# A complete hand-synchronised kernel: alignment attention, then three masked attention layers, on two interleaved batch chains with split-precision weights

A Trainium2 kernel in raw Bass, reviewed for correctness before it was run.

## The reference

~~~python
import numpy as np
import jax
import jax.numpy as jnp
def _softmax(x, axis=-1):
    return jax.nn.softmax(x, axis=axis)
def _gelu(x):
    return jax.nn.gelu(x, approximate=True)
def _silu(x):
    return jax.nn.silu(x)
def _sigmoid(x):
    return jax.nn.sigmoid(x)
def _layernorm(x, axis=-1, eps=1e-05):
    m = jnp.mean(x, axis=axis, keepdims=True)
    v = jnp.var(x, axis=axis, keepdims=True)
    return (x - m) / jnp.sqrt(v + eps)
def _scatter_add(tgt, idx, src, axis=0):
    return tgt.at[idx].add(src)
def _segment_sum(src, seg, n):
    return jax.ops.segment_sum(src, seg, n)
kernel_name = 'mk_xattn_seq_d2_seqx_r4_2eff22'
def setup_inputs(seed: int=0):
    np.random.seed(seed)
    _w = jnp.asarray
    def _rec_inputs():
        import jax
        import jax.numpy as jnp
        _rk = jax.random.key(seed)
        x = -1.528e-05 + 0.9999 * jax.random.normal(jax.random.fold_in(_rk, 1), (64, 256, 256), jnp.float32)
        _lenS = 256 - jax.random.randint(jax.random.fold_in(_rk, 7), (64,), 0, max(1, 256 // 4) + 1, jnp.int32)
        _lenS2 = 77 - jax.random.randint(jax.random.fold_in(_rk, 8), (64,), 0, max(1, 77 // 4) + 1, jnp.int32)
        _ctx_1024P = jax.random.normal(jax.random.fold_in(_rk, 11), (64, 16, 256), jnp.float32)
        _ctx_1024c = jax.random.dirichlet(jax.random.fold_in(_rk, 511), 0.3 * jnp.ones((16,), jnp.float32), (64, 77))
        _ctx_1024t = jnp.einsum('bsk,bkd->bsd', _ctx_1024c, _ctx_1024P)
        _ctx_1024t = _ctx_1024t * jax.lax.rsqrt(jnp.mean(jnp.square(_ctx_1024t)) + 1e-12) * 0.953939
        ctx_1024 = -0.000520686 + 1.00062 * (_ctx_1024t + 0.3 * jax.random.normal(jax.random.fold_in(_rk, 611), (64, 77, 256), jnp.float32))
        return (x, ctx_1024)
    x, ctx_1024 = _rec_inputs()
    def _L0_xattn_setup():
        import jax, jax.numpy as jnp
        import numpy as np
        HIDDEN_NUMS = 128
        key = jax.random.key(seed)
        k1, k2, k3 = jax.random.split(key, 3)
        B, S, T, H2 = (32, 256, 64, 2 * HIDDEN_NUMS)
        target_hidden_states = jax.random.normal(k1, (B, T, H2), dtype=jnp.float32)
        hidden_states = jax.random.normal(k2, (B, S, H2), dtype=jnp.float32)
        trans_W = jax.random.uniform(k3, (4 * HIDDEN_NUMS, H2), dtype=jnp.float32, minval=-0.01, maxval=0.01)
        trans_b = jnp.zeros((H2,), dtype=jnp.float32)
        return {'target_hidden_states': target_hidden_states, 'hidden_states': hidden_states, 'trans_W': trans_W, 'trans_b': trans_b}
    _L0_xattn_all = _L0_xattn_setup()
    _L0_xattn_in = {k: v for k, v in _L0_xattn_all.items() if k in ('trans_W', 'trans_b')}
    del _L0_xattn_all
    def _L1_xattn_setup():
        import jax, jax.numpy as jnp
        import numpy as np
        NEG = -4294967295.0
        EPS = 1e-08
        H = 4
        L = 3
        def _layer_norm(x, g, b):
            mean = jnp.mean(x, axis=-1, keepdims=True)
            std = jnp.std(x, axis=-1, keepdims=True, ddof=1)
            return g * (x - mean) / (std + EPS) + b
        def _mha_layer(q, k, v, Wq, bq, Wk, bk, Wv, bv, gamma, beta):
            B, Sq, d = q.shape
            Sk = k.shape[1]
            dh = d // H
            Q = jax.nn.relu(q @ Wq + bq)
            K = jax.nn.relu(k @ Wk + bk)
            V = jax.nn.relu(v @ Wv + bv)
            Qh = Q.reshape(B, Sq, H, dh).transpose(2, 0, 1, 3)
            Kh = K.reshape(B, Sk, H, dh).transpose(2, 0, 1, 3)
            Vh = V.reshape(B, Sk, H, dh).transpose(2, 0, 1, 3)
            scores = jnp.einsum('hbqd,hbkd->hbqk', Qh, Kh) / jnp.sqrt(jnp.float32(dh))
            key_mask = jnp.sign(jnp.abs(jnp.sum(k, axis=-1)))
            scores = jnp.where(key_mask[None, :, None, :] == 0.0, NEG, scores)
            attn = jax.nn.softmax(scores, axis=-1)
            query_mask = jnp.sign(jnp.abs(jnp.sum(q, axis=-1)))
            attn = attn * query_mask[None, :, :, None]
            out = jnp.einsum('hbqk,hbkd->hbqd', attn, Vh)
            out = out.transpose(1, 2, 0, 3).reshape(B, Sq, d)
            out = out + q
            return _layer_norm(out, gamma, beta)
        key = jax.random.key(seed)
        ks = jax.random.split(key, 8)
        B, S, d = (2, 512, 256)
        inp = {'queries': jax.random.normal(ks[0], (B, S, d), jnp.float32), 'keys': jax.random.normal(ks[1], (B, S, d), jnp.float32), 'values': jax.random.normal(ks[2], (B, S, d), jnp.float32), 'Wq': jax.random.normal(ks[3], (L, d, d), jnp.float32) * 0.02, 'bq': jnp.zeros((L, d), jnp.float32), 'Wk': jax.random.normal(ks[4], (L, d, d), jnp.float32) * 0.02, 'bk': jnp.zeros((L, d), jnp.float32), 'Wv': jax.random.normal(ks[5], (L, d, d), jnp.float32) * 0.02, 'bv': jnp.zeros((L, d), jnp.float32), 'gamma': jnp.ones((L, d), jnp.float32), 'beta': jnp.zeros((L, d), jnp.float32), 'Wff': jax.random.normal(ks[6], (L, d, d), jnp.float32) * 0.02, 'bff': jnp.zeros((L, d), jnp.float32)}
        return inp
    _L1_xattn_all = _L1_xattn_setup()
    _L1_xattn_in = {k: v for k, v in _L1_xattn_all.items() if k in ('Wq', 'bq', 'Wk', 'bk', 'Wv', 'bv', 'gamma', 'beta', 'Wff', 'bff')}
    del _L1_xattn_all
    return {'x': x, 'ctx_1024': ctx_1024, 'L0_xattn_trans_W': _L0_xattn_in['trans_W'], 'L0_xattn_trans_b': _L0_xattn_in['trans_b'], 'L1_xattn_Wq': _L1_xattn_in['Wq'], 'L1_xattn_bq': _L1_xattn_in['bq'], 'L1_xattn_Wk': _L1_xattn_in['Wk'], 'L1_xattn_bk': _L1_xattn_in['bk'], 'L1_xattn_Wv': _L1_xattn_in['Wv'], 'L1_xattn_bv': _L1_xattn_in['bv'], 'L1_xattn_gamma': _L1_xattn_in['gamma'], 'L1_xattn_beta': _L1_xattn_in['beta'], 'L1_xattn_Wff': _L1_xattn_in['Wff'], 'L1_xattn_bff': _L1_xattn_in['bff']}
def reference(x, ctx_1024, L0_xattn_trans_W, L0_xattn_trans_b, L1_xattn_Wq, L1_xattn_bq, L1_xattn_Wk, L1_xattn_bk, L1_xattn_Wv, L1_xattn_bv, L1_xattn_gamma, L1_xattn_beta, L1_xattn_Wff, L1_xattn_bff):
    import jax
    import jax.numpy as jnp
    def _L0_xattn_ref(target_hidden_states, hidden_states, trans_W, trans_b):
        import jax, jax.numpy as jnp
        import numpy as np
        HIDDEN_NUMS = 128
        scores = jnp.einsum('bsd,btd->bst', hidden_states, target_hidden_states)
        attn = jax.nn.softmax(scores, axis=-1)
        ti = jnp.einsum('bst,btd->bsd', attn, target_hidden_states)
        cat = jnp.concatenate([hidden_states, ti], axis=-1)
        hi_new = jnp.tanh(jnp.einsum('bsf,fd->bsd', cat, trans_W) + trans_b)
        return hi_new + hidden_states
    def _L1_xattn_ref(queries, keys, values, Wq, bq, Wk, bk, Wv, bv, gamma, beta, Wff, bff):
        import jax, jax.numpy as jnp
        import numpy as np
        NEG = -4294967295.0
        EPS = 1e-08
        H = 4
        L = 3
        def _layer_norm(x, g, b):
            mean = jnp.mean(x, axis=-1, keepdims=True)
            std = jnp.std(x, axis=-1, keepdims=True, ddof=1)
            return g * (x - mean) / (std + EPS) + b
        def _mha_layer(q, k, v, Wq, bq, Wk, bk, Wv, bv, gamma, beta):
            B, Sq, d = q.shape
            Sk = k.shape[1]
            dh = d // H
            Q = jax.nn.relu(q @ Wq + bq)
            K = jax.nn.relu(k @ Wk + bk)
            V = jax.nn.relu(v @ Wv + bv)
            Qh = Q.reshape(B, Sq, H, dh).transpose(2, 0, 1, 3)
            Kh = K.reshape(B, Sk, H, dh).transpose(2, 0, 1, 3)
            Vh = V.reshape(B, Sk, H, dh).transpose(2, 0, 1, 3)
            scores = jnp.einsum('hbqd,hbkd->hbqk', Qh, Kh) / jnp.sqrt(jnp.float32(dh))
            key_mask = jnp.sign(jnp.abs(jnp.sum(k, axis=-1)))
            scores = jnp.where(key_mask[None, :, None, :] == 0.0, NEG, scores)
            attn = jax.nn.softmax(scores, axis=-1)
            query_mask = jnp.sign(jnp.abs(jnp.sum(q, axis=-1)))
            attn = attn * query_mask[None, :, :, None]
            out = jnp.einsum('hbqk,hbkd->hbqd', attn, Vh)
            out = out.transpose(1, 2, 0, 3).reshape(B, Sq, d)
            out = out + q
            return _layer_norm(out, gamma, beta)
        q, k, v = (queries, keys, values)
        enc = q
        for i in range(L):
            enc = _mha_layer(q, k, v, Wq[i], bq[i], Wk[i], bk[i], Wv[i], bv[i], gamma[i], beta[i])
            enc = jax.nn.leaky_relu(enc @ Wff[i] + bff[i], negative_slope=0.2) + enc
            q, k, v = (enc, enc, enc)
        return enc
    x = _L0_xattn_ref(ctx_1024, x, L0_xattn_trans_W, L0_xattn_trans_b)
    x = _L1_xattn_ref(x, ctx_1024, ctx_1024, L1_xattn_Wq, L1_xattn_bq, L1_xattn_Wk, L1_xattn_bk, L1_xattn_Wv, L1_xattn_bv, L1_xattn_gamma, L1_xattn_beta, L1_xattn_Wff, L1_xattn_bff)
    return x
_drawn_inputs = setup_inputs
def setup_inputs(seed=0):
    import zlib
    import numpy as np
    out = dict(_drawn_inputs(seed))
    spreads = {'L0_xattn_trans_b': (0.0, 0.1),
     'L1_xattn_bq': (0.0, 0.8),
     'L1_xattn_bk': (0.0, 0.8),
     'L1_xattn_bv': (0.0, 0.1),
     'L1_xattn_gamma': (1.0, 0.2),
     'L1_xattn_beta': (0.0, 0.1),
     'L1_xattn_bff': (0.0, 0.1)}
    factors = {'L1_xattn_Wq': 8.0, 'L1_xattn_Wk': 8.0}
    for name, (base, spread) in spreads.items():
        noise = np.random.default_rng([zlib.crc32(name.encode()), seed]).standard_normal(out[name].shape)
        drawn = base * np.exp(spread * noise) if base else spread * noise
        out[name] = jnp.asarray(drawn.astype(out[name].dtype))
    for name, factor in factors.items():
        out[name] = (out[name] * factor).astype(out[name].dtype)
    return out
~~~

## The kernel

A first version; none has passed the check yet.

The kernel keeps all weights resident in SBUF as float32r high and low parts and runs each projection except layer 0's K projection (plain fp32, from `wk0`) as three float32r matmuls, so that results stay close to fp32. Batches are processed in pairs. Each chain owns four PSUM banks, and the two chains run half a schedule apart so that every engine has other work while one chain waits. The key mask is folded into K, into V and into an extra column of V, which also yields the softmax denominator. Explicit semaphores order every producer and consumer, and loads and stores are issued from the sync engine.

~~~python
from contextlib import ExitStack
import numpy as np
import concourse.bass as bass
from concourse import mybir
ALU = mybir.AluOpType
ACT = mybir.ActivationFunctionType
AX = mybir.AxisListType
F32 = mybir.dt.float32
F32R = mybir.dt.float32r
BF16 = mybir.dt.bfloat16
P = 128
LAYERS = 3
HEADS = 4
EPS = 1e-8
LEAK = 0.2
COL_BQ, COL_BK, COL_GAMMA, COL_BETA, COL_BFF, COL_BT = 0, 1, 2, 3, 4, 5
HEAD_OF_SLOT = [0, 2, 1, 3]
ISSUE_ORDER = [0, 2, 1, 3]
def build_program(nc, x_t, ctx_t, ctx_n, w_align, w_qkvf, columns, bv_row, identity, out_t):
    batches, D, S = x_t.shape
    T_CTX = ctx_n.shape[1]
    DT = D // P
    ST = S // P
    DH = D // HEADS
    ROUNDS = batches // 2
    CTX_PAD = T_CTX + T_CTX % 2
    VH = DH + 1
    assert D == 2 * P and S == 2 * P and DH == 64 and batches % 2 == 0 and T_CTX < P
    CHAINS = range(2)
    with ExitStack() as ctx:
        def sb(name, shape, dt=F32):
            return ctx.enter_context(nc.sbuf_tensor(name, shape, dt))
        def sb2(name, shape, dt=F32):
            return [sb(f"{name}_{c}", shape, dt) for c in "ab"]
        def sem(name):
            return ctx.enter_context(nc.semaphore(name))
        def sem2(name):
            return [sem(f"{name}_{c}") for c in "ab"]
        stage_w = sb("stage_w", [P, 2, 4, D])
        wa_hi = sb("wa_hi", [P, 2 * DT, D], F32R)
        wa_lo = sb("wa_lo", [P, 2 * DT, D], F32R)
        w_hi = sb("w_hi", [P, LAYERS, 4, DT, D], F32R)
        w_lo = sb("w_lo", [P, LAYERS, 4, DT, D], F32R)
        wk0 = sb("wk0", [P, DT, D])
        cols = sb("cols", [P, 6, LAYERS, DT])
        bq_scaled = sb("bq_scaled", [P, LAYERS, DT])
        ident = sb("ident", [P, P])
        ident_bf = sb("ident_bf", [P, P], BF16)
        ones_f = sb("ones_f", [P, P])
        ones_r = sb("ones_r", [P, P], F32R)
        half = sb("half", [P, ST])
        bv = sb("bv", [P, LAYERS, D])
        bv_hi = sb("bv_hi", [P, LAYERS, D], F32R)
        bv_split = sb("bv_split", [P, LAYERS, D], F32R)
        xt = sb2("xt", [P, DT, S])
        xt_hi = sb2("xt_hi", [P, DT, S], F32R)
        xt_lo = sb2("xt_lo", [P, DT, S], F32R)
        ct = sb2("ct", [P, DT, CTX_PAD])
        ct_hi = sb2("ct_hi", [P, DT, CTX_PAD], F32R)
        ct_lo = sb2("ct_lo", [P, DT, CTX_PAD], F32R)
        cn = sb2("cn", [P, D])
        c_sum = sb2("c_sum", [P, 1])
        c_keep = sb2("c_keep", [P, 1])
        align_nmax = sb2("align_nmax", [P, ST])
        align_sum = sb2("align_sum", [P, ST])
        align_rsum = sb2("align_rsum", [P, ST])
        align_e = sb2("align_e", [P, ST, T_CTX])
        align_p = sb2("align_p", [P, ST, T_CTX])
        align_pt = sb2("align_pt", [P, S])
        cw = sb2("cw", [P, D])
        th = sb2("th", [P, DT, S])
        enc_t = sb2("enc_t", [P, DT, S])
        enc_hi = sb2("enc_hi", [P, DT, S], F32R)
        enc_lo = sb2("enc_lo", [P, DT, S], F32R)
        enc_n = sb2("enc_n", [P, ST, D])
        enc_sum = sb2("enc_sum", [P, ST])
        keep_q = sb2("keep_q", [P, ST])
        keep_k = sb2("keep_k", [P, ST])
        keep_bf = sb2("keep_bf", [P, ST], BF16)
        keep_row = sb2("keep_row", [P, S])
        any_keep = sb2("any_keep", [P, 1])
        none_keep = sb2("none_keep", [P, 1])
        keep_v = sb2("keep_v", [P, ST])
        qt = sb2("qt", [P, DT, S])
        kt_raw = sb2("kt_raw", [P, DT, S])
        kt = sb2("kt", [P, DT, S])
        v = sb2("v", [P, ST, HEADS, VH])
        nmax = sb2("nmax", [P, ST, HEADS])
        prob = sb2("prob", [P, ST, HEADS, S])
        prob_t = sb2("prob_t", [P, HEADS, ST, S])
        rsum = sb2("rsum", [P, ST, HEADS])
        rscale = sb2("rscale", [P, ST, HEADS])
        att = sb2("att", [P, ST, D])
        res = sb2("res", [P, ST, D])
        bn = sb2("bn", [P, ST, 6])
        mv = sb2("mv", [P, ST, 2])
        var = sb2("var", [P, ST])
        std = sb2("std", [P, ST])
        std_eps = sb2("std_eps", [P, ST])
        rstd = sb2("rstd", [P, ST])
        z = sb2("z", [P, ST, D])
        ln_t = sb2("ln_t", [P, DT, S])
        ln_hi = sb2("ln_hi", [P, DT, S], F32R)
        ln_lo = sb2("ln_lo", [P, DT, S], F32R)
        ff = sb2("ff", [P, DT, S])
        ffl = sb2("ffl", [P, DT, S])
        ps = [ctx.enter_context(nc.psum_tensor(f"ps_{c}", [P, 4, 512], F32)) for c in "ab"]
        const_in = sem("const_in")
        w_in = sem("w_in")
        wk0_in = sem("wk0_in")
        w_split = sem("w_split")
        const_rd = sem("const_rd")
        bias_rd = sem("bias_rd")
        pad_rd = sem("pad_rd")
        batch_in = sem2("batch_in")
        out_sent = sem2("out_sent")
        al_sc_mm, al_cw_mm, al_pt_mm, al_x_mm = (sem2(s) for s in ("al_sc_mm", "al_cw_mm", "al_pt_mm", "al_x_mm"))
        nat_mm, q_mm, k_mm, row_mm, v_mm = (sem2(s) for s in ("nat_mm", "q_mm", "k_mm", "row_mm", "v_mm"))
        sc_mm, pt_mm, av_mm, zt_mm, ff_mm = (sem2(s) for s in ("sc_mm", "pt_mm", "av_mm", "zt_mm", "ff_mm"))
        al_e_rd, cw_rd, th_rd = (sem2(s) for s in ("al_e_rd", "cw_rd", "th_rd"))
        nat_rd, q_rd, kraw_rd, v_rd, p_rd = (sem2(s) for s in ("nat_rd", "q_rd", "kraw_rd", "v_rd", "p_rd"))
        pta_rd, lnt_rd, u_rd = (sem2(s) for s in ("pta_rd", "lnt_rd", "u_rd"))
        x_split, ct_split, csum_rd, ckeep_rd = (sem2(s) for s in ("x_split", "ct_split", "csum_rd", "ckeep_rd"))
        al_max_rd, al_rs_rd, al_p_rd, al_pt_rd = (sem2(s) for s in ("al_max_rd", "al_rs_rd", "al_p_rd", "al_pt_rd"))
        keepq_rd, keepk_rd, row_rd, any_rd, none_rd = (sem2(s) for s in ("keepq_rd", "keepk_rd", "row_rd", "any_rd", "none_rd"))
        keepv_rd, vcol_rd, max_rd, ptd_rd = (sem2(s) for s in ("keepv_rd", "vcol_rd", "max_rd", "ptd_rd"))
        rsum_rd, rscale_rd, att_rd, res_rd, bn_rd = (sem2(s) for s in ("rsum_rd", "rscale_rd", "att_rd", "res_rd", "bn_rd"))
        mv_rd, var_rd, stde_rd, rstd_rd, z_rd = (sem2(s) for s in ("mv_rd", "var_rd", "stde_rd", "rstd_rd", "z_rd"))
        lnhi_rd, ffl_rd, enc_rd, enchi_rd, final_rd = (sem2(s) for s in ("lnhi_rd", "ffl_rd", "enc_rd", "enchi_rd", "final_rd"))
        k_rd, std_rd, lnlo_rd, enclo_rd = (sem2(s) for s in ("k_rd", "std_rd", "lnlo_rd", "enclo_rd"))
        def nth(it, l, j=1, per=1):
            return it * (LAYERS * per) + (l * per + j)
        def key_blocks(l):
            return [(0, T_CTX)] if l == 0 else [(s * P, P) for s in range(ST)]
        def bank2(c, b):
            return ps[c][:, b].rearrange("p (m s) -> p m s", m=2)
        STEPS = [("align_scores", 0), ("align_turn", 0), ("align_out", 0)]
        for l in range(LAYERS):
            STEPS += [(s, l) for s in ("natural", "project", "scores", "turn", "mix", "norm", "feed")]
        LAG = len(STEPS) // 2
        def run_steps(engine_fori, do):
            def chain_round(it, last):
                for n in range(len(STEPS)):
                    a = n + LAG
                    if a < len(STEPS):
                        do(STEPS[a][0], 0, it, STEPS[a][1])
                    elif not last:
                        do(STEPS[a - len(STEPS)][0], 0, it + 1, STEPS[a - len(STEPS)][1])
                    do(STEPS[n][0], 1, it, STEPS[n][1])
            for n in range(LAG):
                do(STEPS[n][0], 0, 0, STEPS[n][1])
            with engine_fori(0, ROUNDS - 1) as it:
                chain_round(it, False)
            chain_round(ROUNDS - 1, True)
        block = ctx.enter_context(nc.Block())
        W_LOADS = 1 + LAYERS
        @block.sync
        def _(sp):
            def load(c, b):
                sp.dma_start(xt[c][:], x_t[b].rearrange("(k p) s -> p k s", p=P)).then_inc(batch_in[c], 16)
                sp.dma_start(ct[c][:, :, 0:T_CTX], ctx_t[b].rearrange("(k p) s -> p k s", p=P)).then_inc(batch_in[c], 16)
                sp.dma_start(cn[c][0:T_CTX, :], ctx_n[b]).then_inc(batch_in[c], 16)
            sp.dma_start(cols[:], columns).then_inc(const_in, 16)
            sp.dma_start(ident[:], identity).then_inc(const_in, 16)
            sp.dma_start(bv[0:1], bv_row).then_inc(const_in, 16)
            sp.dma_start(bv[32:33], bv_row).then_inc(const_in, 16)
            sp.dma_start(stage_w[:, 0], w_align.rearrange("(k p) n -> p k n", p=P)).then_inc(w_in, 16)
            for c in CHAINS:
                load(c, c)
            n = 1
            for l in range(LAYERS):
                for pair in range(2):
                    if n >= 2:
                        sp.wait_ge(w_split, 2 * (n - 1))
                    sp.dma_start(stage_w[:, n % 2].rearrange("p (w k) n -> p w k n", w=2),
                                 w_qkvf[l, 2 * pair:2 * pair + 2].rearrange("w (k p) n -> p w k n", p=P)).then_inc(w_in, 16)
                    n += 1
            sp.dma_start(wk0[:], w_qkvf[0, 1].rearrange("(k p) n -> p k n", p=P)).then_inc(wk0_in, 16)
            def next_batch(c, it):
                sp.wait_ge(enc_rd[c], nth(it, 0))
                sp.wait_ge(k_mm[c], nth(it, 0))
                sp.wait_ge(v_mm[c], nth(it, 0))
                load(c, (it + 1) * 2 + c)
            def store(c, it):
                sp.wait_ge(final_rd[c], it + 1)
                sp.dma_start(out_t[it * 2 + c].rearrange("(k p) s -> p k s", p=P), enc_t[c][:]).then_inc(out_sent[c], 16)
            with sp.Fori(0, ROUNDS - 1) as it:
                for c in CHAINS:
                    next_batch(c, it)
                    store(c, it)
            for c in CHAINS:
                store(c, ROUNDS - 1)
            for c in CHAINS:
                sp.wait_ge(out_sent[c], 16 * ROUNDS)
        @block.tensor
        def _(pe):
            def three(out, a_hi, a_lo, b_hi, b_lo, first, last):
                pe.matmul(out, a_hi, b_hi, start=first, stop=False)
                pe.matmul(out, a_hi, b_lo, start=False, stop=False)
                return pe.matmul(out, a_lo, b_hi, start=False, stop=last)
            def project(out, l, w, hi, lo):
                for m in range(DT):
                    for k in range(DT):
                        mm = three(out[:, m, :], w_hi[:, l, w, k, m * P:(m + 1) * P], w_lo[:, l, w, k, m * P:(m + 1) * P],
                                   hi[:, k, :], lo[:, k, :], k == 0, k == DT - 1)
                return mm
            def align_scores(c, it, l):
                pe.wait_ge(batch_in[c], it * 48 + 48)
                pe.wait_ge(u_rd[c], nth(it, 0, 0))
                for s in range(ST):
                    for k in range(DT):
                        mm = pe.matmul(ps[c][:, 0, s * P:s * P + T_CTX], xt[c][:, k, s * P:(s + 1) * P],
                                       ct[c][:, k, 0:T_CTX], start=k == 0, stop=k == DT - 1)
                mm.then_inc(al_sc_mm[c], 1)
                pe.wait_ge(ct_split[c], 2 * it + 2)
                for k in range(DT):
                    mm = three(ps[c][0:T_CTX, 1, 0:D], ct_hi[c][:, k, 0:T_CTX], ct_lo[c][:, k, 0:T_CTX],
                               wa_hi[:, DT + k, :], wa_lo[:, DT + k, :], k == 0, k == DT - 1)
                mm.then_inc(al_cw_mm[c], 1)
                pe.wait_ge(x_split[c], 2 * it + 2)
                for m in range(DT):
                    for k in range(DT):
                        three(ps[c][:, 2 + m, 0:S], wa_hi[:, k, m * P:(m + 1) * P], wa_lo[:, k, m * P:(m + 1) * P],
                              xt_hi[c][:, k, :], xt_lo[c][:, k, :], k == 0, False)
            def align_turn(c, it, l):
                pe.wait_ge(al_p_rd[c], it + 1)
                for s in range(ST):
                    mm = pe.transpose(ps[c][0:T_CTX, 0, s * P:(s + 1) * P], align_p[c][:, s, :], ident[:])
                mm.then_inc(al_pt_mm[c], 1)
            def align_out(c, it, l):
                pe.wait_ge(al_pt_rd[c], it + 1)
                pe.wait_ge(cw_rd[c], it + 1)
                for m in range(DT):
                    mm = pe.matmul(ps[c][:, 2 + m, 0:S], cw[c][0:T_CTX, m * P:(m + 1) * P], align_pt[c][0:T_CTX, :],
                                   start=False, stop=True)
                mm.then_inc(al_x_mm[c], 1)
            def natural(c, it, l):
                pe.wait_ge(enc_rd[c], nth(it, l))
                if l == 0:
                    pe.wait_ge(th_rd[c], it + 1)
                else:
                    pe.wait_ge(lnt_rd[c], nth(it, l, 0))
                for s in range(ST):
                    for m in range(DT):
                        mm = pe.transpose(bank2(c, 2)[:, s, m * P:(m + 1) * P], enc_t[c][:, m, s * P:(s + 1) * P], ident[:])
                mm.then_inc(nat_mm[c], 1)
            def proj(c, it, l):
                pe.wait_ge(enchi_rd[c], nth(it, l))
                pe.wait_ge(enclo_rd[c], nth(it, l))
                if l == 0:
                    pe.wait_ge(al_pt_rd[c], it + 1)
                    pe.wait_ge(cw_rd[c], it + 1)
                    pe.wait_ge(th_rd[c], it + 1)
                else:
                    pe.wait_ge(att_rd[c], nth(it, l, 0))
                    pe.wait_ge(u_rd[c], nth(it, l, 0))
                project(bank2(c, 0), l, 0, enc_hi[c], enc_lo[c]).then_inc(q_mm[c], 1)
                if l == 0:
                    for m in range(DT):
                        for k in range(DT):
                            mm = pe.matmul(bank2(c, 1)[:, m, 0:T_CTX], wk0[:, k, m * P:(m + 1) * P], ct[c][:, k, 0:T_CTX],
                                           start=k == 0, stop=k == DT - 1)
                else:
                    mm = project(bank2(c, 1), l, 1, enc_hi[c], enc_lo[c])
                mm.then_inc(k_mm[c], 1)
                pe.wait_ge(keepk_rd[c], 2 * nth(it, l))
                for b, (t, n) in enumerate(key_blocks(l)):
                    mm = pe.matmul(ps[c][:, 3, t:t + n], keep_bf[c][0:n, b:b + 1].broadcast_to([n, P]), ident_bf[0:n, 0:n],
                                   start=True, stop=True)
                mm.then_inc(row_mm[c], 1)
                pe.wait_ge(nat_rd[c], nth(it, l))
                a_hi, a_lo = (ct_hi, ct_lo) if l == 0 else (enc_hi, enc_lo)
                for b, (t, n) in enumerate(key_blocks(l)):
                    out = bank2(c, 2)[0:n, b, :]
                    for k in range(DT):
                        three(out, a_hi[c][:, k, t:t + n], a_lo[c][:, k, t:t + n], w_hi[:, l, 2, k, :], w_lo[:, l, 2, k, :],
                              k == 0, False)
                    mm = pe.matmul(out, ones_r[:, 0:n], bv_split[:, l, :], start=False, stop=True)
                mm.then_inc(v_mm[c], 1)
            def scores(c, it, l):
                n = T_CTX if l == 0 else S
                pe.wait_ge(q_rd[c], nth(it, l))
                pe.wait_ge(k_rd[c], nth(it, l))
                for s in range(ST):
                    if s == 1:
                        pe.wait_ge(v_rd[c], nth(it, l))
                        pe.wait_ge(row_rd[c], nth(it, l))
                    for j in ISSUE_ORDER:
                        h = HEAD_OF_SLOT[j]
                        rows = slice(DH * (h % 2), DH * (h % 2) + DH)
                        mm = pe.matmul(bank2(c, 2 * s + j // 2)[:, j % 2, 0:n], qt[c][rows, h // 2, s * P:(s + 1) * P],
                                       kt[c][rows, h // 2, 0:n], start=True, stop=True)
                    mm.then_inc(sc_mm[c], 1)
            def turn(c, it, l):
                for j in range(HEADS):
                    pe.wait_ge(p_rd[c], nth(it, l, HEADS + j + 1, 2 * HEADS))
                    for b, (t, n) in enumerate(key_blocks(l)):
                        for s in range(ST):
                            mm = pe.transpose(bank2(c, j)[0:n, b, s * P:(s + 1) * P], prob[c][:, s, j, t:t + n], ident[:])
                    mm.then_inc(pt_mm[c], 1)
            def mix(c, it, l):
                pe.wait_ge(vcol_rd[c], nth(it, l))
                pe.wait_ge(v_rd[c], nth(it, l))
                pe.wait_ge(pta_rd[c], nth(it, l, 1, 2))
                pe.wait_ge(ptd_rd[c], nth(it, l, 1, 2))
                blocks = key_blocks(l)
                for j in range(HEADS):
                    h = HEAD_OF_SLOT[j]
                    if j == 2:
                        pe.wait_ge(pta_rd[c], nth(it, l, 2, 2))
                    if j == 3:
                        pe.wait_ge(ptd_rd[c], nth(it, l, 2, 2))
                    for s in range(ST):
                        for b, (t, n) in enumerate(blocks):
                            mm = pe.matmul(ps[c][:, s, h * VH:(h + 1) * VH], prob_t[c][0:n, j, b, s * P:(s + 1) * P],
                                           v[c][0:n, b, h, :], start=b == 0, stop=b == len(blocks) - 1)
                mm.then_inc(av_mm[c], 1)
            def norm(c, it, l):
                pe.wait_ge(z_rd[c], 2 * nth(it, l))
                for m in range(DT):
                    for s in range(ST):
                        mm = pe.transpose(bank2(c, 2)[:, m, s * P:(s + 1) * P], z[c][:, s, m * P:(m + 1) * P], ident[:])
                mm.then_inc(zt_mm[c], 1)
            def feed(c, it, l):
                pe.wait_ge(lnhi_rd[c], nth(it, l))
                pe.wait_ge(lnlo_rd[c], nth(it, l))
                project(bank2(c, 3), l, 3, ln_hi[c], ln_lo[c]).then_inc(ff_mm[c], 1)
            steps = dict(align_scores=align_scores, align_turn=align_turn, align_out=align_out, natural=natural,
                         project=proj, scores=scores, turn=turn, mix=mix, norm=norm, feed=feed)
            pe.wait_ge(const_in, 64)
            pe.wait_ge(const_rd, 4)
            pe.wait_ge(bias_rd, 3)
            pe.wait_ge(w_split, 2 * (1 + 2 * LAYERS))
            pe.wait_ge(wk0_in, 16)
            run_steps(pe.Fori, lambda name, c, it, l: steps[name](c, it, l))
        @block.scalar
        def _(act):
            def col(kind, l, m):
                return cols[:, kind, l, m:m + 1]
            def align_scores(c, it, l):
                act.wait_ge(al_max_rd[c], it + 1)
                for s in range(ST):
                    act.activation(align_e[c][:, s, :], ps[c][:, 0, s * P:s * P + T_CTX], ACT.Exp,
                                   bias=align_nmax[c][:, s:s + 1], accum_out=align_sum[c][:, s:s + 1]).then_inc(al_e_rd[c], 1)
                act.wait_ge(al_cw_mm[c], it + 1)
                act.activation(cw[c][0:T_CTX, :], ps[c][0:T_CTX, 1, 0:D], ACT.Copy).then_inc(cw_rd[c], 1)
            def align_out(c, it, l):
                act.wait_ge(al_x_mm[c], it + 1)
                for m in range(DT):
                    ins = act.activation(th[c][:, m, :], ps[c][:, 2 + m, 0:S], ACT.Tanh, bias=col(COL_BT, 0, m))
                ins.then_inc(th_rd[c], 1)
            def natural(c, it, l):
                act.wait_ge(nat_mm[c], nth(it, l))
                for s in range(ST):
                    ins = act.activation(enc_n[c][:, s, :], bank2(c, 2)[:, s, :], ACT.Copy, accum_out=enc_sum[c][:, s:s + 1])
                ins.then_inc(nat_rd[c], 1)
            def proj(c, it, l):
                act.wait_ge(q_mm[c], nth(it, l))
                for m in range(DT):
                    ins = act.activation(qt[c][:, m, :], bank2(c, 0)[:, m, :], ACT.Relu, bias=bq_scaled[:, l, m:m + 1],
                                         scale=float(DH) ** -0.5)
                ins.then_inc(q_rd[c], 1)
                n = T_CTX if l == 0 else S
                act.wait_ge(k_mm[c], nth(it, l))
                act.wait_ge(k_rd[c], nth(it, l, 0))
                for m in range(DT):
                    ins = act.activation(kt_raw[c][:, m, 0:n], bank2(c, 1)[:, m, 0:n], ACT.Relu, bias=col(COL_BK, l, m))
                ins.then_inc(kraw_rd[c], 1)
                act.wait_ge(v_mm[c], nth(it, l))
                act.wait_ge(keepv_rd[c], nth(it, l))
                for b, (t, k) in enumerate(key_blocks(l)):
                    ins = act.activation(v[c][0:k, b, :, 0:DH], bank2(c, 2)[0:k, b, :].rearrange("p (h d) -> p h d", h=HEADS),
                                         ACT.Relu, scale=keep_v[c][0:k, b:b + 1])
                ins.then_inc(v_rd[c], 1)
            def scores(c, it, l):
                n = T_CTX if l == 0 else S
                for s in range(ST):
                    act.wait_ge(max_rd[c], nth(it, l, s + 1, ST))
                    for j in range(HEADS):
                        act.activation(prob[c][:, s, j, 0:n], bank2(c, 2 * s + j // 2)[:, j % 2, 0:n], ACT.Exp,
                                       bias=nmax[c][:, s, j:j + 1]).then_inc(p_rd[c], 1)
            def turn(c, it, l):
                n, nb = (T_CTX, 1) if l == 0 else (P, ST)
                for i, j in enumerate((0, 2)):
                    act.wait_ge(pt_mm[c], nth(it, l, j + 1, HEADS))
                    act.activation(prob_t[c][0:n, j, 0:nb, :], bank2(c, j)[0:n, 0:nb, :], ACT.Copy).then_inc(pta_rd[c], 1)
            def norm(c, it, l):
                act.wait_ge(zt_mm[c], nth(it, l))
                for m in range(DT):
                    ins = act.activation(ln_t[c][:, m, :], bank2(c, 2)[:, m, :], ACT.Identity, bias=col(COL_BETA, l, m),
                                         scale=col(COL_GAMMA, l, m))
                ins.then_inc(lnt_rd[c], 1)
            def feed(c, it, l):
                act.wait_ge(ff_mm[c], nth(it, l))
                for m in range(DT):
                    ins = act.activation(ff[c][:, m, :], bank2(c, 3)[:, m, :], ACT.Identity, bias=col(COL_BFF, l, m))
                ins.then_inc(u_rd[c], 1)
            steps = dict(align_scores=align_scores, align_out=align_out, natural=natural, project=proj, scores=scores,
                         turn=turn, norm=norm, feed=feed)
            act.wait_ge(const_in, 64)
            act.wait_ge(const_rd, 4)
            run_steps(act.Fori, lambda name, c, it, l: steps[name](c, it, l) if name in steps else None)
        @block.gpsimd
        def _(pool):
            def proj(c, it, l):
                n = T_CTX if l == 0 else S
                pool.wait_ge(row_rd[c], nth(it, l))
                pool.wait_ge(kraw_rd[c], nth(it, l))
                pool.tensor_tensor(kt[c][:, :, 0:n], kt_raw[c][:, :, 0:n],
                                   keep_row[c][:, 0:n].unsqueeze(1).broadcast_to([P, DT, n]), ALU.mult).then_inc(k_rd[c], 1)
            def mix(c, it, l):
                pool.wait_ge(var_rd[c], nth(it, l))
                pool.tensor_tensor(std[c][:], var[c][:], half[:], ALU.pow).then_inc(std_rd[c], 1)
            def norm(c, it, l):
                pool.wait_ge(lnhi_rd[c], nth(it, l))
                pool.tensor_tensor(ln_lo[c][:], ln_t[c][:], ln_hi[c][:].bitcast(F32), ALU.subtract).then_inc(lnlo_rd[c], 1)
            def enc_low(c, it, l):
                pool.wait_ge(enchi_rd[c], nth(it, l))
                pool.tensor_tensor(enc_lo[c][:], enc_t[c][:], enc_hi[c][:].bitcast(F32), ALU.subtract).then_inc(enclo_rd[c], 1)
            def align_out(c, it, l):
                enc_low(c, it, 0)
            def feed(c, it, l):
                if l < LAYERS - 1:
                    enc_low(c, it, l + 1)
            steps = dict(align_out=align_out, project=proj, mix=mix, norm=norm, feed=feed)
            pool.wait_ge(const_rd, 4)
            run_steps(pool.Fori, lambda name, c, it, l: steps[name](c, it, l) if name in steps else None)
        @block.vector
        def _(dve):
            dve.memset(ones_f[:], 1.0).then_inc(bias_rd, 1)
            dve.memset(half[:], 0.5).then_inc(const_rd, 1)
            for c in CHAINS:
                dve.memset(ct_hi[c][:].bitcast(F32), 0.0).then_inc(pad_rd, 1)
                dve.memset(ct_lo[c][:].bitcast(F32), 0.0).then_inc(pad_rd, 1)
            dve.memset(bv_split[:].bitcast(F32), 0.0).then_inc(pad_rd, 1)
            dve.wait_ge(const_in, 64)
            dve.tensor_copy(ident_bf[:], ident[:]).then_inc(const_rd, 1)
            dve.tensor_scalar(bq_scaled[:], cols[:, COL_BQ], float(DH) ** -0.5, None, ALU.mult).then_inc(const_rd, 1)
            dve.wait_ge(bias_rd, 1)
            dve.tensor_copy(ones_r[:], ones_f[:]).then_inc(const_rd, 1)
            dve.tensor_copy(bv_hi[32:33], bv[32:33]).then_inc(pad_rd, 1)
            dve.wait_ge(pad_rd, 6)
            dve.tensor_copy(bv_split[0:1], bv[0:1]).then_inc(bias_rd, 1)
            dve.tensor_tensor(bv_split[32:33], bv[32:33], bv_hi[32:33].bitcast(F32), ALU.subtract).then_inc(bias_rd, 1)
            dests = [(wa_hi[:], wa_lo[:])]
            for l in range(LAYERS):
                for pair in range(2):
                    dests.append(tuple(w[:, l, 2 * pair:2 * pair + 2].rearrange("p w k n -> p (w k) n") for w in (w_hi, w_lo)))
            for n, (hi, lo) in enumerate(dests):
                dve.wait_ge(w_in, 16 * (n + 1))
                dve.tensor_copy(hi, stage_w[:, n % 2]).then_inc(w_split, 1)
                dve.wait_ge(w_split, 2 * n + 1)
                dve.tensor_tensor(lo, stage_w[:, n % 2], hi.bitcast(F32), ALU.subtract).then_inc(w_split, 1)
            def align_scores(c, it, l):
                dve.wait_ge(batch_in[c], it * 48 + 48)
                dve.wait_ge(pad_rd, 6)
                dve.tensor_copy(ct_hi[c][:, :, 0:T_CTX], ct[c][:, :, 0:T_CTX]).then_inc(ct_split[c], 1)
                dve.tensor_copy(xt_hi[c][:], xt[c][:]).then_inc(x_split[c], 1)
                dve.wait_ge(ct_split[c], 2 * it + 1)
                dve.tensor_tensor(ct_lo[c][:, :, 0:T_CTX], ct[c][:, :, 0:T_CTX], ct_hi[c][:, :, 0:T_CTX].bitcast(F32),
                                  ALU.subtract).then_inc(ct_split[c], 1)
                dve.wait_ge(x_split[c], 2 * it + 1)
                dve.tensor_tensor(xt_lo[c][:], xt[c][:], xt_hi[c][:].bitcast(F32), ALU.subtract).then_inc(x_split[c], 1)
                dve.tensor_reduce(c_sum[c][0:T_CTX], cn[c][0:T_CTX, :], AX.X, ALU.add).then_inc(csum_rd[c], 1)
                dve.wait_ge(csum_rd[c], it + 1)
                dve.tensor_scalar(c_keep[c][0:T_CTX], c_sum[c][0:T_CTX], 0.0, None, ALU.not_equal).then_inc(ckeep_rd[c], 1)
                dve.wait_ge(al_sc_mm[c], it + 1)
                dve.tensor_reduce(align_nmax[c][:], ps[c][:, 0, 0:S].rearrange("p (s t) -> p s t", s=ST)[:, :, 0:T_CTX], AX.X,
                                  ALU.max, negate=True).then_inc(al_max_rd[c], 1)
                dve.wait_ge(al_e_rd[c], 2 * it + 2)
                dve.reciprocal(align_rsum[c][:], align_sum[c][:]).then_inc(al_rs_rd[c], 1)
                dve.wait_ge(al_rs_rd[c], it + 1)
                dve.tensor_tensor(align_p[c][:], align_e[c][:], align_rsum[c][:].unsqueeze(2).broadcast_to([P, ST, T_CTX]),
                                  ALU.mult).then_inc(al_p_rd[c], 1)
            def align_turn(c, it, l):
                dve.wait_ge(al_pt_mm[c], it + 1)
                dve.tensor_copy(align_pt[c][0:T_CTX, :], ps[c][0:T_CTX, 0, 0:S]).then_inc(al_pt_rd[c], 1)
            def align_out(c, it, l):
                dve.wait_ge(th_rd[c], it + 1)
                dve.wait_ge(out_sent[c], 16 * it)
                dve.tensor_tensor(enc_t[c][:], th[c][:], xt[c][:], ALU.add).then_inc(enc_rd[c], 1)
                enc_high(c, it, 0)
            def enc_high(c, it, l):
                dve.wait_ge(enc_rd[c], nth(it, l))
                dve.tensor_copy(enc_hi[c][:], enc_t[c][:]).then_inc(enchi_rd[c], 1)
            def natural(c, it, l):
                dve.wait_ge(nat_rd[c], nth(it, l))
                dve.tensor_scalar(keep_q[c][:], enc_sum[c][:], 0.0, None, ALU.not_equal).then_inc(keepq_rd[c], 1)
                n, nb = (T_CTX, 1) if l == 0 else (P, ST)
                if l == 0:
                    src = c_keep[c][0:n, 0:1]
                else:
                    dve.wait_ge(keepq_rd[c], nth(it, l))
                    src = keep_q[c][:]
                dve.tensor_copy(keep_k[c][0:n, 0:nb], src).then_inc(keepk_rd[c], 1)
                dve.tensor_copy(keep_bf[c][0:n, 0:nb], src).then_inc(keepk_rd[c], 1)
            def proj(c, it, l):
                n, nb, keys = (T_CTX, 1, T_CTX) if l == 0 else (P, ST, S)
                dve.wait_ge(row_mm[c], nth(it, l))
                dve.tensor_copy(keep_row[c][:, 0:keys], ps[c][:, 3, 0:keys]).then_inc(row_rd[c], 1)
                dve.wait_ge(row_rd[c], nth(it, l))
                dve.tensor_reduce(any_keep[c][:], keep_row[c][:, 0:keys], AX.X, ALU.max).then_inc(any_rd[c], 1)
                dve.wait_ge(any_rd[c], nth(it, l))
                dve.tensor_scalar(none_keep[c][:], any_keep[c][:], -1.0, 1.0, ALU.mult, ALU.add).then_inc(none_rd[c], 1)
                dve.wait_ge(none_rd[c], nth(it, l))
                dve.tensor_scalar(keep_v[c][0:n, 0:nb], keep_k[c][0:n, 0:nb], none_keep[c][0:n, 0:1], None,
                                  ALU.max).then_inc(keepv_rd[c], 1)
                dve.wait_ge(keepv_rd[c], nth(it, l))
                dve.tensor_copy(v[c][0:n, 0:nb, :, DH], keep_v[c][0:n, 0:nb].unsqueeze(2).broadcast_to([n, nb, HEADS])
                                ).then_inc(vcol_rd[c], 1)
            def scores(c, it, l):
                n = T_CTX if l == 0 else S
                for s in range(ST):
                    dve.wait_ge(sc_mm[c], nth(it, l, s + 1, ST))
                    dve.tensor_reduce(nmax[c][:, s, :], ps[c][:, 2 * s:2 * s + 2].rearrange("p b (j t) -> p (b j) t", j=2)[:, :, 0:n],
                                      AX.X, ALU.max, negate=True).then_inc(max_rd[c], 1)
            def turn(c, it, l):
                n, nb = (T_CTX, 1) if l == 0 else (P, ST)
                for i, j in enumerate((1, 3)):
                    dve.wait_ge(pt_mm[c], nth(it, l, j + 1, HEADS))
                    dve.tensor_copy(prob_t[c][0:n, j, 0:nb, :], bank2(c, j)[0:n, 0:nb, :]).then_inc(ptd_rd[c], 1)
            def mix(c, it, l):
                dve.wait_ge(av_mm[c], nth(it, l))
                o = ps[c][:, 0:ST, 0:HEADS * VH].rearrange("p s (h d) -> p s h d", h=HEADS)
                dve.reciprocal(rsum[c][:], o[:, :, :, DH]).then_inc(rsum_rd[c], 1)
                dve.wait_ge(rsum_rd[c], nth(it, l))
                dve.tensor_tensor(rscale[c][:], rsum[c][:], keep_q[c][:].unsqueeze(2).broadcast_to([P, ST, HEADS]),
                                  ALU.mult).then_inc(rscale_rd[c], 1)
                dve.wait_ge(rscale_rd[c], nth(it, l))
                dve.tensor_tensor(att[c][:].rearrange("p s (h d) -> p s h d", h=HEADS), o[:, :, :, 0:DH],
                                  rscale[c][:].unsqueeze(3).broadcast_to([P, ST, HEADS, DH]), ALU.mult).then_inc(att_rd[c], 1)
                dve.wait_ge(att_rd[c], nth(it, l))
                dve.tensor_tensor(res[c][:], att[c][:], enc_n[c][:], ALU.add).then_inc(res_rd[c], 1)
                dve.wait_ge(res_rd[c], nth(it, l))
                for s in range(ST):
                    dve.bn_stats(bn[c][:, s, :], res[c][:, s, :]).then_inc(bn_rd[c], 1)
                dve.wait_ge(bn_rd[c], 2 * nth(it, l))
                for s in range(ST):
                    dve.bn_aggr(mv[c][:, s, :], bn[c][:, s, :]).then_inc(mv_rd[c], 1)
                dve.wait_ge(mv_rd[c], 2 * nth(it, l))
                dve.tensor_scalar(var[c][:], mv[c][:, :, 1], D / (D - 1.0), None, ALU.mult).then_inc(var_rd[c], 1)
                dve.wait_ge(std_rd[c], nth(it, l))
                dve.tensor_scalar(std_eps[c][:], std[c][:], EPS, None, ALU.add).then_inc(stde_rd[c], 1)
                dve.wait_ge(stde_rd[c], nth(it, l))
                dve.reciprocal(rstd[c][:], std_eps[c][:]).then_inc(rstd_rd[c], 1)
                dve.wait_ge(rstd_rd[c], nth(it, l))
                for s in range(ST):
                    dve.tensor_scalar(z[c][:, s, :], res[c][:, s, :], mv[c][:, s, 0:1], rstd[c][:, s:s + 1], ALU.subtract,
                                      ALU.mult).then_inc(z_rd[c], 1)
            def norm(c, it, l):
                dve.wait_ge(lnt_rd[c], nth(it, l))
                dve.tensor_copy(ln_hi[c][:], ln_t[c][:]).then_inc(lnhi_rd[c], 1)
            def feed(c, it, l):
                dve.wait_ge(u_rd[c], nth(it, l))
                dve.scalar_tensor_tensor(ffl[c][:], ff[c][:], LEAK, ff[c][:], ALU.mult, ALU.max).then_inc(ffl_rd[c], 1)
                dve.wait_ge(ffl_rd[c], nth(it, l))
                last = l == LAYERS - 1
                dve.tensor_tensor(enc_t[c][:], ffl[c][:], ln_t[c][:], ALU.add).then_inc(final_rd[c] if last else enc_rd[c], 1)
                if not last:
                    enc_high(c, it, l + 1)
            steps = dict(align_scores=align_scores, align_turn=align_turn, align_out=align_out, natural=natural,
                         project=proj, scores=scores, turn=turn, mix=mix, norm=norm, feed=feed)
            run_steps(dve.Fori, lambda name, c, it, l: steps[name](c, it, l))
def columns_of(vectors):
    n, layers, d = vectors.shape
    return np.ascontiguousarray(vectors.reshape(n, layers, d // P, P).transpose(3, 0, 1, 2))
def kernel(**inputs):
    import concourse.bacc as bacc
    from concourse.bass_utils import run_bass_kernel_spmd
    a = {k: np.asarray(x) for k, x in inputs.items()}
    bt = a["L0_xattn_trans_b"]
    arrays = {
        "x_t": np.ascontiguousarray(a["x"].transpose(0, 2, 1)),
        "ctx_t": np.ascontiguousarray(a["ctx_1024"].transpose(0, 2, 1)),
        "ctx_n": np.ascontiguousarray(a["ctx_1024"]),
        "w_align": np.ascontiguousarray(a["L0_xattn_trans_W"]),
        "w_qkvf": np.ascontiguousarray(np.stack([a["L1_xattn_Wq"], a["L1_xattn_Wk"], a["L1_xattn_Wv"], a["L1_xattn_Wff"]], 1)),
        "columns": columns_of(np.stack([a["L1_xattn_bq"], a["L1_xattn_bk"], a["L1_xattn_gamma"], a["L1_xattn_beta"],
                                        a["L1_xattn_bff"], np.stack([bt] * LAYERS)])),
        "bv_row": np.ascontiguousarray(a["L1_xattn_bv"][None]),
        "identity": np.eye(P, dtype=np.float32),
    }
    nc = bacc.Bacc("TRN2", target_bir_lowering=False, num_devices=1)
    aps = [nc.dram_tensor(f"in_{n}", x.shape, mybir.dt.from_np(x.dtype), kind="ExternalInput").ap() for n, x in arrays.items()]
    b, s, d = a["x"].shape
    out = nc.dram_tensor("out_t", (b, d, s), F32, kind="ExternalOutput").ap()
    build_program(nc, *aps, out)
    r = run_bass_kernel_spmd(nc, [{f"in_{n}": x for n, x in arrays.items()}], core_ids=[0])
    return np.ascontiguousarray(r.results[0]["out_t"].transpose(0, 2, 1))
~~~

## The check

The check is the build for the chip, then a run in the instruction-level simulator with its race detector on. The run must end, and the outputs must be finite and agree with the reference within bounds. The ways it can end:

A. it passes
B. a data race: two accesses to the same memory (SBUF, PSUM or DRAM) that nothing orders, a PSUM bank conflict among them
C. a semaphore race: a wait that different increments can meet, or an increment or clear that is not ordered with a wait and can change what the wait sees
D. deadlock or hang: instructions wait on each other for ever, whether the build finds the cycle, the simulator stops, or the run times out
E. NaN or inf turns up in an output or on the way
F. wrong values: finite, but they differ from the reference by more than the check allows
G. a read of memory that was never written or still holds another tile's data, or an access out of bounds
H. the build refuses the kernel: no space, an operand or instruction that the hardware rules do not allow, or a check of the builder such as low-precision accumulation
I. the chip stops the program with an error

## The review, before the run

**Semaphore counts.**
- Each compute semaphore is incremented by one engine only, so an intermediate count names one instruction.
- `enc_rd` gets three increments a round: one in `align_out` and two from `feed` with l<2. That matches `nth(it, l)`.
- `p_rd` gets eight per layer. `turn` waits for `HEADS + j + 1`, meaning all of s=0 and slot j of s=1.
- `keepk_rd`, `bn_rd`, `mv_rd` and `z_rd` get two per layer and are waited at `2 * nth`.
- `const_rd` reaches 4, `bias_rd` 3, `pad_rd` 6 and `w_split` 14, all as waited.

**DMA semaphores.**
- `const_in` is waited only at its full total of 64.
- `batch_in` is waited only at multiples of 48. The next load follows `enc_rd`, `k_mm` and `v_mm`, so both waiters have already passed.
- `out_sent` has one store in flight per chain.
- `w_in` is different. The alignment load (n=0) is issued, and the first weight pair (n=1) follows with no wait, because of `if n >= 2: sp.wait_ge(w_split, 2 * (n - 1))`. Both increment `w_in` by 16.
- The vector engine then runs `dve.wait_ge(w_in, 16 * (n + 1))`. For n=0 it wants 16 while two transfers can contribute up to 32. For n=1 it wants 32 while loads 1 and 2 may both be in flight.
- The Trainium skill's page "DMA: Bandwidth & Descriptors" says that completion is not FIFO per issuing engine and asks for one semaphore per in-flight slot. The wait can therefore pass on a mixture, and `tensor_copy(hi, stage_w[:, n % 2])` would read a partly landed slot.
- Slot reuse itself is guarded correctly by `w_split`. What is ambiguous is the arrival wait. This place deserves the least trust; the open question is whether the detector treats one queue's transfers as ordered.

**PSUM, per chain.**
- Bank 0: the score max precedes exp through `al_max_rd`, and the transposes follow `al_p_rd`. `proj` waits for `al_pt_rd` or `att_rd`.
- Bank 1: released by `cw_rd`, then `k_rd`, then `ptd_rd`, then `att_rd`.
- Bank 2: released by `th_rd` or `lnt_rd`, then `nat_rd`, `v_rd`, and the second `pta_rd`.
- Bank 3: released to the row matmul by `u_rd` and, in layer 0, `th_rd`, to the scores by `row_rd`, and after the transposes by the second `ptd_rd`.
- In `scores`, slots 0 and 1 use rows 0–63 in one bank and slots 2 and 3 use rows 64–127 in the next. Row tiles never share a bank.
- The open groups in banks 2 and 3 between `align_scores` and `align_out` see no other `start=True`. Other groups sharing a bank run one after another.

**SBUF reuse.** `enc_t` is rewritten after `nat_rd`, after Pool's `enclo_rd` (through PE and `row_mm`) and after `out_sent`. `kt_raw` waits for the previous `k_rd`. `prob`, `prob_t`, `v`, `ln_*` and `xt_hi` are all ordered through a later PE increment. `c_keep` is read without its own wait, but later self-waits of the vector engine cover it. ACT and DVE write disjoint columns of `v`.

**Deadlock.** All engines follow one step order, and each wait names the same or an earlier step. SP's order (load 0, store 0, load 1, store 1) always supplies a batch before its use.

**Space.** About 79 KB shared plus two times 65 KB gives roughly 209.6 KB, against about 212,800 bytes usable. It is tight but fits. There are 133 semaphores and all eight PSUM banks are used.

**Builder doubts.** `ct_hi` is a float32r stationary operand with 77 columns, which is odd. `bv_split` and `ct_hi` are zeroed through an F32 bitcast, while `ones_r` is rounded by a copy. A rule on float32r operands could refuse either.

**Layouts and numerics.** Slot and head order agree, because the output goes to `h * VH`. The bias split over rows 0 and 32 sums to bv. The D/(D-1) factor gives ddof=1. Masked keys score 0 and are dropped by `keep_v`, and the all-masked case becomes uniform. The denominators are positive. Reads stay within 77 rows where only 77 are written.

Chances: A 0.27, B 0.06, C 0.45, D 0.02, E 0.01, F 0.04, G 0.01, H 0.13, I 0.01.

Forecast: C

## The result

The version failed with a semaphore race.

~~~text
SemaphoreRace: DVE (I-2422) waits for semaphore $101 w_in >= 16, which can be met by SP (I-56) (incremented it to 16) and also by SP (I-63) (incremented it to 32): on hardware the wait may pass after either.
~~~

## The repair

A later version passed the same check. Against the failing version:

~~~diff
--- before.py
+++ after.py
@@ -106,7 +106,7 @@
         ffl = sb2("ffl", [P, DT, S])
         ps = [ctx.enter_context(nc.psum_tensor(f"ps_{c}", [P, 4, 512], F32)) for c in "ab"]
         const_in = sem("const_in")
-        w_in = sem("w_in")
+        w_in = [sem(f"w_in_{n}") for n in range(2)]
         wk0_in = sem("wk0_in")
         w_split = sem("w_split")
         const_rd = sem("const_rd")
@@ -164,7 +164,7 @@
             sp.dma_start(ident[:], identity).then_inc(const_in, 16)
             sp.dma_start(bv[0:1], bv_row).then_inc(const_in, 16)
             sp.dma_start(bv[32:33], bv_row).then_inc(const_in, 16)
-            sp.dma_start(stage_w[:, 0], w_align.rearrange("(k p) n -> p k n", p=P)).then_inc(w_in, 16)
+            sp.dma_start(stage_w[:, 0], w_align.rearrange("(k p) n -> p k n", p=P)).then_inc(w_in[0], 16)
             for c in CHAINS:
                 load(c, c)
             n = 1
@@ -173,7 +173,7 @@
                     if n >= 2:
                         sp.wait_ge(w_split, 2 * (n - 1))
                     sp.dma_start(stage_w[:, n % 2].rearrange("p (w k) n -> p w k n", w=2),
-                                 w_qkvf[l, 2 * pair:2 * pair + 2].rearrange("w (k p) n -> p w k n", p=P)).then_inc(w_in, 16)
+                                 w_qkvf[l, 2 * pair:2 * pair + 2].rearrange("w (k p) n -> p w k n", p=P)).then_inc(w_in[n % 2], 16)
                     n += 1
             sp.dma_start(wk0[:], w_qkvf[0, 1].rearrange("(k p) n -> p k n", p=P)).then_inc(wk0_in, 16)
             def next_batch(c, it):
@@ -447,7 +447,7 @@
                 for pair in range(2):
                     dests.append(tuple(w[:, l, 2 * pair:2 * pair + 2].rearrange("p w k n -> p (w k) n") for w in (w_hi, w_lo)))
             for n, (hi, lo) in enumerate(dests):
-                dve.wait_ge(w_in, 16 * (n + 1))
+                dve.wait_ge(w_in[n % 2], 16 * (n // 2 + 1))
                 dve.tensor_copy(hi, stage_w[:, n % 2]).then_inc(w_split, 1)
                 dve.wait_ge(w_split, 2 * n + 1)
                 dve.tensor_tensor(lo, stage_w[:, n % 2], hi.bitcast(F32), ALU.subtract).then_inc(w_split, 1)
@@ -535,6 +535,7 @@
                 for s in range(ST):
                     dve.bn_stats(bn[c][:, s, :], res[c][:, s, :]).then_inc(bn_rd[c], 1)
                 dve.wait_ge(bn_rd[c], 2 * nth(it, l))
+                dve.wait_ge(const_in, 64)
                 for s in range(ST):
                     dve.bn_aggr(mv[c][:, s, :], bn[c][:, s, :]).then_inc(mv_rd[c], 1)
                 dve.wait_ge(mv_rd[c], 2 * nth(it, l))
~~~

## Which parts matter

Each of these was run through the same check:

- only the part of the repair at lines 538 to 538 (from `for s in range(ST):`) of the failing version: failed with a semaphore race, as before
- the repair without its part at lines 538 to 538 (from `for s in range(ST):`) of the failing version: passed the check

## Why

The fault is one semaphore, `w_in`, shared by two loads that can be in flight at once. The staging buffer `stage_w` has two slots. The sync engine issues the alignment weights into slot 0 with `.then_inc(w_in, 16)`, then the six batch loads of `load(c, c)`, then the first weight pair (n=1) into slot 1.

The only throttle is `if n >= 2: sp.wait_ge(w_split, 2 * (n - 1))`. It does not apply to n=1, so load 1 is issued without waiting for load 0 to land. Both add 16 to `w_in`.

The vector engine consumes with `dve.wait_ge(w_in, 16 * (n + 1))`. For n=0 it asks for 16. If load 0 finishes first, load 0 takes the count to 16; if load 1 also finishes, the count goes to 32. Nothing orders the two completions, so a value of at least 16 does not say whose data has landed.

The tool states exactly this: `w_in >= 16` can be met by SP (I-56), which took it to 16, and by SP (I-63), which took it to 32. Counting the code from the alignment load, six batch DMAs separate it from the first weight pair. That fits a distance of seven between I-56 and I-63 if the DMAs are numbered consecutively.

The same ambiguity exists in later trips by reading, though the message names only the first. Load 2 is issued once `w_split` reaches 2, which only says that load 0 has been split. Loads 1 and 2 may then be in flight together while the vector engine waits for 32.

The throttle protects slot reuse: load n is issued after `w_split` reaches 2(n-1), so load n-2 in the same slot has been read by both vector instructions. What it does not do is make the arrival count unambiguous.

The repair makes `w_in` a list with one semaphore per slot. It increments `w_in[n % 2]` (`w_in[0]` for the alignment load) and waits with `dve.wait_ge(w_in[n % 2], 16 * (n // 2 + 1))`.
- Slot 0 receives loads 0, 2, 4 and 6, with waits of 16, 32, 48 and 64.
- Slot 1 receives loads 1, 3 and 5, with waits of 16, 32 and 48.

By the existing `w_split` wait, load n is issued only after the vector engine has passed its arrival wait for load n-2. Each semaphore therefore has at most one load outstanding, and each wait value has one transfer that can meet it. This cures the ambiguity and does not merely hide it. The four changed `w_in` lines belong together, since the list, the increments and the wait must agree.

The added `dve.wait_ge(const_in, 64)` before `bn_aggr` has nothing to do with the fault. The vector engine already waits for that value near its start, and `const_in` never falls. The runs agree: that line alone fails as before, and the repair without it passes.

A different cure would keep one semaphore and hold each load until the previous one has been split, which gives up the overlap of the two slots (not run). The evidence does not settle whether the later waits would have been reported separately.

## On a chip

Harm is possible on a chip: the Trainium skill's page "DMA: Bandwidth & Descriptors" says that the engines carrying a DMA finish independently and each add 1 to its semaphore, and that two DMAs in flight on one semaphore were seen on trn2 to let a wait pass while some partitions were still stale. Here an engine that has finished both loads could supply counts that a slower engine still owes for load 0, so `tensor_copy(hi, stage_w[:, n % 2])` and the subtraction after it could read bytes that have not landed and leave wrong values in `wa_hi` and `wa_lo`. No run on a chip is shown, and the six batch loads queued between the two may make the overlap less likely but do not order it.

## The review in hindsight

The review named the fault and forecast the right letter. The deciding step was reading `if n >= 2` as a throttle that leaves load 1 free, then setting it beside the wait: "For n=0 it wants 16 while two transfers can contribute up to 32." It also separated slot reuse, which `w_split` does guard, from arrival, which it does not. That separation kept a correct-looking handshake from hiding the fault.

It left open "whether the detector treats one queue's transfers as ordered". The run answers this: all these loads go out from the sync engine, and the detector still treats their completions as unordered.

Its doubts about odd float32r widths and the F32 bitcast memsets are closed by the later version, which passes with those lines unchanged. Its checks of space, PSUM banks and the remaining semaphores are consistent with that pass.

## What to carry to other kernels

For every DMA semaphore, count how many transfers can be in flight when a wait on it is evaluated. If the count exceeds one, the wait is below the total that all of them together reach, and nothing orders the issue of the transfers it does not count after that wait or after the completion of those it counts, the wait does not identify which data has landed. A handshake that protects a double buffer from being overwritten does not by itself make its arrival count unambiguous, so look hard at the first loads, which such a handshake lets through unthrottled. One semaphore per slot, with one transfer per fill and the slot reloaded only after every consumer has passed the arrival wait and finished reading, gives each wait value a single source.
